# Routing and shared-expert block: ordering of the ScalarE activation stages and the matching event list

A Trainium2 kernel in raw Bass, reviewed for correctness before it was run.

## The reference

~~~python
import numpy as np
import jax
import jax.numpy as jnp
def _softmax(x, axis=-1):
    return jax.nn.softmax(x, axis=axis)
def _gelu(x):
    return jax.nn.gelu(x, approximate=True)
def _silu(x):
    return jax.nn.silu(x)
def _sigmoid(x):
    return jax.nn.sigmoid(x)
def _layernorm(x, axis=-1, eps=1e-05):
    m = jnp.mean(x, axis=axis, keepdims=True)
    v = jnp.var(x, axis=axis, keepdims=True)
    return (x - m) / jnp.sqrt(v + eps)
def _scatter_add(tgt, idx, src, axis=0):
    return tgt.at[idx].add(src)
def _segment_sum(src, seg, n):
    return jax.ops.segment_sum(src, seg, n)
kernel_name = 'mk_decoder_postln_d1_seqx_r8_1b9ce9'
def setup_inputs(seed: int=0):
    np.random.seed(seed)
    _w = jnp.asarray
    def _rec_inputs():
        import jax
        import jax.numpy as jnp
        _rk = jax.random.key(seed)
        x = 7.22e-05 + 1 * jax.random.normal(jax.random.fold_in(_rk, 1), (32, 64, 512), jnp.float32)
        _lenS = 64 - jax.random.randint(jax.random.fold_in(_rk, 7), (32,), 0, max(1, 64 // 4) + 1, jnp.int32)
        _lenS2 = 64 - jax.random.randint(jax.random.fold_in(_rk, 8), (32,), 0, max(1, 64 // 4) + 1, jnp.int32)
        _ctx_4096P = jax.random.normal(jax.random.fold_in(_rk, 11), (32, 16, 512), jnp.float32)
        _ctx_4096c = jax.random.dirichlet(jax.random.fold_in(_rk, 511), 0.3 * jnp.ones((16,), jnp.float32), (32, 64))
        _ctx_4096t = jnp.einsum('bsk,bkd->bsd', _ctx_4096c, _ctx_4096P)
        _ctx_4096t = _ctx_4096t * jax.lax.rsqrt(jnp.mean(jnp.square(_ctx_4096t)) + 1e-12) * 0.953939
        ctx_4096 = 4.13588e-05 + 0.999923 * (_ctx_4096t + 0.3 * jax.random.normal(jax.random.fold_in(_rk, 611), (32, 64, 512), jnp.float32))
        _validS = jnp.arange(64)[None, :] < _lenS[:, None]
        _validS2 = jnp.arange(64)[None, :] < _lenS2[:, None]
        _causal = jnp.tril(jnp.ones((64, 64), dtype=bool))
        mask_BxSxS2_ff1 = jnp.where(jnp.ones((32, 64, 64), dtype=bool), 1.0, 0.0).astype(jnp.float32)
        return (x, ctx_4096, mask_BxSxS2_ff1)
    x, ctx_4096, mask_BxSxS2_ff1 = _rec_inputs()
    def _L0_attn_setup():
        import jax, jax.numpy as jnp
        import numpy as np
        import math
        B, L, D, H = (32, 64, 512, 32)
        HD = D // H
        key = jax.random.key(seed)
        ks = jax.random.split(key, 9)
        s = 1.0 / math.sqrt(D)
        return {'x': jax.random.normal(ks[0], (B, L, D), jnp.float32), 'Wq': jax.random.normal(ks[1], (D, D), jnp.float32) * s, 'bq': jax.random.normal(ks[2], (D,), jnp.float32) * s, 'Wk': jax.random.normal(ks[3], (D, D), jnp.float32) * s, 'bk': jax.random.normal(ks[4], (D,), jnp.float32) * s, 'Wv': jax.random.normal(ks[5], (D, D), jnp.float32) * s, 'bv': jax.random.normal(ks[6], (D,), jnp.float32) * s, 'Wo': jax.random.normal(ks[7], (D, D), jnp.float32) * s, 'bo': jax.random.normal(ks[8], (D,), jnp.float32) * s}
    _L0_attn_all = _L0_attn_setup()
    _L0_attn_in = {k: v for k, v in _L0_attn_all.items() if k in ('Wq', 'bq', 'Wk', 'bk', 'Wv', 'bv', 'Wo', 'bo')}
    del _L0_attn_all
    def _L0_xattn_setup():
        import jax, jax.numpy as jnp
        import numpy as np
        N_Q_HEADS = 32
        N_KV_HEADS = 8
        D_MODEL = 512
        D_K = 128
        D_V = 128
        ROPE_BASE = 10000.0
        def _rope(x):
            d = x.shape[-1]
            s = x.shape[2]
            inv_freq = 1.0 / ROPE_BASE ** (jnp.arange(0, d, 2, dtype=jnp.float32) / d)
            ang = jnp.arange(s, dtype=jnp.float32)[:, None] * inv_freq[None, :]
            cos = jnp.concatenate([jnp.cos(ang), jnp.cos(ang)], axis=-1)[None, None]
            sin = jnp.concatenate([jnp.sin(ang), jnp.sin(ang)], axis=-1)[None, None]
            x1, x2 = (x[..., :d // 2], x[..., d // 2:])
            rot = jnp.concatenate([-x2, x1], axis=-1)
            return x * cos + rot * sin
        key = jax.random.key(seed)
        ks = jax.random.split(key, 8)
        bs, s = (2, 128)
        inp = {'query': jax.random.normal(ks[0], (bs, s, D_MODEL), dtype=jnp.float32), 'key': jax.random.normal(ks[1], (bs, s, D_MODEL), dtype=jnp.float32), 'value': jax.random.normal(ks[2], (bs, s, D_MODEL), dtype=jnp.float32), 'mask': jnp.ones((bs, s, s), dtype=jnp.float32), 'wq': jax.random.normal(ks[3], (D_MODEL, N_Q_HEADS * D_K), dtype=jnp.float32) * 0.02, 'wk': jax.random.normal(ks[4], (D_MODEL, N_KV_HEADS * D_K), dtype=jnp.float32) * 0.02, 'wv': jax.random.normal(ks[5], (D_MODEL, N_KV_HEADS * D_V), dtype=jnp.float32) * 0.02, 'wo': jax.random.normal(ks[6], (N_Q_HEADS * D_V, D_MODEL), dtype=jnp.float32) * 0.02}
        return inp
    _L0_xattn_all = _L0_xattn_setup()
    _L0_xattn_in = {k: v for k, v in _L0_xattn_all.items() if k in ('wq', 'wk', 'wv', 'wo')}
    del _L0_xattn_all
    def _L0_ffn_setup():
        import jax, jax.numpy as jnp
        import numpy as np
        H = 512
        I = 256
        E = 16
        TOPK = 4
        SI = 256
        key = jax.random.key(seed)
        ks = jax.random.split(key, 9)
        s = 0.02
        return {'hidden_states': jax.random.normal(ks[0], (2, 256, H), dtype=jnp.float32), 'gate_w': jax.random.normal(ks[1], (E, H), dtype=jnp.float32) * s, 'bias': jnp.zeros((E,), dtype=jnp.float32), 'Wg': jax.random.normal(ks[2], (E, I, H), dtype=jnp.float32) * s, 'Wu': jax.random.normal(ks[3], (E, I, H), dtype=jnp.float32) * s, 'Wd': jax.random.normal(ks[4], (E, H, I), dtype=jnp.float32) * s, 'Sg': jax.random.normal(ks[5], (SI, H), dtype=jnp.float32) * s, 'Su': jax.random.normal(ks[6], (SI, H), dtype=jnp.float32) * s, 'Sd': jax.random.normal(ks[7], (H, SI), dtype=jnp.float32) * s}
    _L0_ffn_all = _L0_ffn_setup()
    _L0_ffn_in = {k: v for k, v in _L0_ffn_all.items() if k in ('gate_w', 'bias', 'Wg', 'Wu', 'Wd', 'Sg', 'Su', 'Sd')}
    del _L0_ffn_all
    return {'x': x, 'ctx_4096': ctx_4096, 'mask_BxSxS2_ff1': mask_BxSxS2_ff1, 'L0_attn_Wq': _L0_attn_in['Wq'], 'L0_attn_bq': _L0_attn_in['bq'], 'L0_attn_Wk': _L0_attn_in['Wk'], 'L0_attn_bk': _L0_attn_in['bk'], 'L0_attn_Wv': _L0_attn_in['Wv'], 'L0_attn_bv': _L0_attn_in['bv'], 'L0_attn_Wo': _L0_attn_in['Wo'], 'L0_attn_bo': _L0_attn_in['bo'], 'L0_xattn_wq': _L0_xattn_in['wq'], 'L0_xattn_wk': _L0_xattn_in['wk'], 'L0_xattn_wv': _L0_xattn_in['wv'], 'L0_xattn_wo': _L0_xattn_in['wo'], 'L0_ffn_gate_w': _L0_ffn_in['gate_w'], 'L0_ffn_bias': _L0_ffn_in['bias'], 'L0_ffn_Wg': _L0_ffn_in['Wg'], 'L0_ffn_Wu': _L0_ffn_in['Wu'], 'L0_ffn_Wd': _L0_ffn_in['Wd'], 'L0_ffn_Sg': _L0_ffn_in['Sg'], 'L0_ffn_Su': _L0_ffn_in['Su'], 'L0_ffn_Sd': _L0_ffn_in['Sd']}
def reference(x, ctx_4096, mask_BxSxS2_ff1, L0_attn_Wq, L0_attn_bq, L0_attn_Wk, L0_attn_bk, L0_attn_Wv, L0_attn_bv, L0_attn_Wo, L0_attn_bo, L0_xattn_wq, L0_xattn_wk, L0_xattn_wv, L0_xattn_wo, L0_ffn_gate_w, L0_ffn_bias, L0_ffn_Wg, L0_ffn_Wu, L0_ffn_Wd, L0_ffn_Sg, L0_ffn_Su, L0_ffn_Sd):
    import jax
    import jax.numpy as jnp
    def _L0_attn_ref(x, Wq, bq, Wk, bk, Wv, bv, Wo, bo):
        import jax, jax.numpy as jnp
        import numpy as np
        import math
        B, L, D, H = (32, 64, 512, 32)
        HD = D // H
        b, l, d = x.shape
        h, hd = (H, HD)
        q = (x @ Wq.T + bq).reshape(b, l, h, hd).transpose(0, 2, 1, 3)
        k = (x @ Wk.T + bk).reshape(b, l, h, hd).transpose(0, 2, 1, 3)
        v = (x @ Wv.T + bv).reshape(b, l, h, hd).transpose(0, 2, 1, 3)
        scores = jnp.einsum('bhqd,bhkd->bhqk', q, k) / math.sqrt(hd)
        causal = jnp.tril(jnp.ones((l, l), bool))
        scores = jnp.where(causal, scores, -jnp.inf)
        att = jax.nn.softmax(scores, axis=-1)
        out = jnp.einsum('bhqk,bhkd->bhqd', att, v)
        out = out.transpose(0, 2, 1, 3).reshape(b, l, d)
        return out @ Wo.T + bo
    def _L0_xattn_ref(query, key, value, mask, wq, wk, wv, wo):
        import jax, jax.numpy as jnp
        import numpy as np
        N_Q_HEADS = 32
        N_KV_HEADS = 8
        D_MODEL = 512
        D_K = 128
        D_V = 128
        ROPE_BASE = 10000.0
        def _rope(x):
            d = x.shape[-1]
            s = x.shape[2]
            inv_freq = 1.0 / ROPE_BASE ** (jnp.arange(0, d, 2, dtype=jnp.float32) / d)
            ang = jnp.arange(s, dtype=jnp.float32)[:, None] * inv_freq[None, :]
            cos = jnp.concatenate([jnp.cos(ang), jnp.cos(ang)], axis=-1)[None, None]
            sin = jnp.concatenate([jnp.sin(ang), jnp.sin(ang)], axis=-1)[None, None]
            x1, x2 = (x[..., :d // 2], x[..., d // 2:])
            rot = jnp.concatenate([-x2, x1], axis=-1)
            return x * cos + rot * sin
        bs, s, _ = query.shape
        g = N_Q_HEADS // N_KV_HEADS
        q = (query @ wq).reshape(bs, s, N_Q_HEADS, D_K).transpose(0, 2, 1, 3)
        k = (key @ wk).reshape(bs, s, N_KV_HEADS, D_K).transpose(0, 2, 1, 3)
        v = (value @ wv).reshape(bs, s, N_KV_HEADS, D_V).transpose(0, 2, 1, 3)
        q = _rope(q)
        k = _rope(k)
        scale = jnp.sqrt(jnp.float32(D_K))
        qg = q.reshape(bs, N_KV_HEADS, g, s, D_K)
        scores = jnp.einsum('bhgqd,bhkd->bhgqk', qg, k) / scale
        masked = jnp.where(mask[:, None, None].astype(bool), scores, -1000000000.0)
        w = jax.nn.softmax(masked, axis=-1)
        out = jnp.einsum('bhgqk,bhkd->bhgqd', w, v)
        out = out.reshape(bs, N_Q_HEADS, s, D_V).transpose(0, 2, 1, 3).reshape(bs, s, N_Q_HEADS * D_V)
        return out @ wo
    def _L0_ffn_ref(hidden_states, gate_w, bias, Wg, Wu, Wd, Sg, Su, Sd):
        import jax, jax.numpy as jnp
        import numpy as np
        H = 512
        I = 256
        E = 16
        TOPK = 4
        SI = 256
        orig_shape = hidden_states.shape
        x = hidden_states.reshape(-1, orig_shape[-1])
        scores = jax.nn.sigmoid(x @ gate_w.T) + bias
        topk_w, topk_idx = jax.lax.top_k(scores, TOPK)
        topk_w = topk_w / (jnp.sum(topk_w, axis=-1, keepdims=True) + 1e-20)
        cw = jnp.sum(jax.nn.one_hot(topk_idx, E, dtype=x.dtype) * topk_w[..., None], axis=1)
        g = jnp.einsum('th,eih->eti', x, Wg)
        u = jnp.einsum('th,eih->eti', x, Wu)
        z = jax.nn.silu(g) * u
        zw = z * cw.T[:, :, None]
        out = jnp.einsum('eti,ehi->th', zw, Wd)
        out = out + jax.nn.silu(x @ Sg.T) * (x @ Su.T) @ Sd.T
        return out.reshape(orig_shape)
    x = _layernorm(x + _L0_attn_ref(x, L0_attn_Wq, L0_attn_bq, L0_attn_Wk, L0_attn_bk, L0_attn_Wv, L0_attn_bv, L0_attn_Wo, L0_attn_bo), axis=-1)
    x = _layernorm(x + _L0_xattn_ref(x, ctx_4096, ctx_4096, mask_BxSxS2_ff1, L0_xattn_wq, L0_xattn_wk, L0_xattn_wv, L0_xattn_wo), axis=-1)
    x = _layernorm(x + _L0_ffn_ref(x, L0_ffn_gate_w, L0_ffn_bias, L0_ffn_Wg, L0_ffn_Wu, L0_ffn_Wd, L0_ffn_Sg, L0_ffn_Su, L0_ffn_Sd), axis=-1)
    return x
_drawn_inputs = setup_inputs
def setup_inputs(seed=0):
    import zlib
    import numpy as np
    out = dict(_drawn_inputs(seed))
    spreads = {'L0_ffn_bias': (0.0, 0.531)}
    factors = {'L0_attn_bq': 5.375,
     'L0_attn_bk': 8.0,
     'L0_xattn_wq': 2.867,
     'L0_xattn_wk': 2.872,
     'L0_ffn_gate_w': 4.333,
     'L0_ffn_Wg': 3.305,
     'L0_ffn_Wu': 3.248,
     'L0_ffn_Wd': 3.241}
    for name, (base, spread) in spreads.items():
        noise = np.random.default_rng([zlib.crc32(name.encode()), seed]).standard_normal(out[name].shape)
        drawn = base * np.exp(spread * noise) if base else spread * noise
        out[name] = jnp.asarray(drawn.astype(out[name].dtype))
    for name, factor in factors.items():
        out[name] = (out[name] * factor).astype(out[name].dtype)
    return out
~~~

## The kernel before

This version deadlocked:

~~~text
DeadlockException: Deadlock detected!
simulate(): machine quiescent with 41 timeline(s) still parked — deadlock:
  core 0 I-21362: parked on SemWait { wait: SyncWait { sync_type: semaphore, id: 158, ant_name: Some("ro_act"), wait_mode: sem_ge_imm, wait_value: Some(8), wait_reg: None }, receive_overhead_ns: 8 }
  core 0 I-21430: parked on SemWait { wait: SyncWait { sync_type: semaphore, id: 157, ant_name: Some("ro_pe"), wait_mode: sem_ge_imm, wait_value: Some(10), wait_reg: None }, receive_overhead_ns: 8 }
  core 0 I-21432: parked on DeviceAcquire { device: Engine { engine: Activation, component: WAIT_STAGE }, role: OTHER, parts: DeviceParts { mask: 65535, mode: 0 } }
  core 0 I-21651: parked on SemWait { wait: SyncWait { sync_type: semaphore, id: 158, ant_name: Some("ro_act"), wait_mode: sem_ge_imm, wait_value: Some(9), wait_reg: None }, receive_overhead_ns: 11 }
  core 0 I-22184: parked on DeviceAcquire { device: Engine { engine: PE, component: WAIT_STAGE }, role: OTHER, parts: DeviceParts { mask: 65535, mode: 0 } }
  core 0 I-22184: parked on SemWait { wait: SyncWait { sync_type: semaphore, id: 159, ant_name: Some("ro_dve"), wait_mode: sem_ge_imm, wait_value: Some(12), wait_reg: None }, receive_overhead_ns: 29 }
  core 0 I-22185: parked on DeviceAcquire { device: Engine { engine: PE, component: WAIT_STAGE }, role: OTHER, parts: DeviceParts { mask: 65535, mode: 0 } }
[cut]
~~~

Parts that the change does not touch are left out, as marked.

~~~python
import concourse.bass as bass
from concourse import mybir
from contextlib import ExitStack
F32, F16, BF16, U32 = mybir.dt.float32, mybir.dt.float16, mybir.dt.bfloat16, mybir.dt.uint32
ALU, ACT, AX = mybir.AluOpType, mybir.ActivationFunctionType, mybir.AxisListType
B, S, D = 32, 64, 512
T = B * S
P = 128
NT = T // P
TQ = 4
NQ = NT // TQ
QT = TQ * P
KD = D // P
H1, HD1 = 32, 16
HG = P // HD1
H2, HKV, HD2 = 32, 8, 128
GQ = H2 // HKV
NE, TOPK, FI = 16, 4, 256
IB = FI // P
ST = P
PICKS = T * TOPK
NTILES = 80
assert NTILES >= (PICKS + NE * (ST - 1)) // ST
COLS = NTILES + 4
RING = 4
DUMMY = 5
EW = KD * 2 * FI + IB * D
EPS = 1e-5
WS = 64.0
OS = 64.0
BIG = 3.0e38
ROUND = 1.5 * 2.0 ** 23
ROOT = float(0x5F3759DF)
# ... lines 34 to 71 left out
def build(nc, x, xT, cT, maskf, wqT, wkT, wvT, b3, woT, bo, xwq, xwk, xwv, xwo,
# ... lines 73 to 75 left out
    with top:
        def sb(name, shape, dt=F32, where=top):
            return where.enter_context(nc.sbuf_tensor(name, shape, dt))
        def sem(name):
            return top.enter_context(nc.semaphore(name))
        bank = [top.enter_context(nc.psum_tensor(f"bank{n}", [P, 512], F32)) for n in range(8)]
# ... lines 82 to 93 left out
        FRONT, OUTW = KD * (GQ + 2) * HD2, GQ * D
# ... lines 95 to 218 left out
        def self_attention(prefetch_ctx, next_front, next_out, next_keys, next_values, ln):
            NG, FW = H1 // HG, 3 * P
            VW = HD1 + 1
            with ExitStack() as ctx:
# ... lines 223 to 246 left out
                SB, PTB, PVB = [bank[2], bank[3]], [bank[4], bank[5]], [bank[6], bank[7]]
# ... lines 248 to 250 left out
                PE = Timeline(sem("sa_pe"), events(["k", "pt0", "pt1", "q", "pt2", "pt3", "s0", "s1", "pv0", "pv1", "oT", "v",
                                                    "s2", "s3", "w0", "w1", "w2", "w3"]), NG,
                              ["pt0", "pt1", "pt2", "pt3", "pv0", "pv1", "oT", "w0", "w1", "w2", "w3"])
                AC = Timeline(sem("sa_act"), events(["kh", "pe0", "pe1", "ke", "ko", "qh", "pe2", "pe3", "ex0", "oh", "vh", "ex1",
                                                     "vb", "ex2", "ex3"], [(3, "pe3", ["wfh"]), (3, "vh", ["wvh"]), (0, "ex3", ["woh"])]), NG,
                              ["pe0", "pe1", "pe2", "pe3", "oh"])
                DV = Timeline(sem("sa_dve"), events(["kl", "pl0", "pl1", "ql", "pl2", "pl3", "mx0", "sb0", "mx1", "rc0", "no0", "rc1", "no1",
# ... lines 258 to 260 left out
                PO = Timeline(sem("sa_pool"), events(["vb"]), NG)
# ... lines 262 to 303 left out
                KQ, V = slice(0, 2 * P), slice(2 * P, 3 * P)
# ... lines 305 to 712 left out
        def cross_attention(cs, sn, s_cn, s_ro, PE, ln, after, xs_rows):
            NG = HKV
            FW = GQ * HD2 + 2 * HD2
            with ExitStack() as ctx:
# ... lines 717 to 720 left out
                NR = 1 + GQ
                x0 = [b(f"x0_{r}", [P, QT]) for r in range(3)]
                xs = [b(f"xs_{r}", [P, QT]) for r in range(3)]
                CH = EW // 2
                rawc, chunk_h, chunk_l = b("rawc", [P, CH]), b("chunk_h", [P, CH], F16), b("chunk_l", [P, CH], F16)
                s_cr, s_cw, s_xr = sem("xa_s_cr"), sem("xa_s_cw"), sem("xa_s_xr")
                rows_h, rows_l = (z.bitcast(F16).rearrange("p (t n) -> p t n", t=TQ)
                                  for z in (raw_out[:, IB * D:2 * IB * D], raw_front[:, KD * 2 * FI:FRONT]))
                rr = [b(f"rr_{r}", [P, QT]) for r in range(2)]
                rkh, rkl = b("rkh", [P, 2 * TQ, S], F16), b("rkl", [P, 2 * TQ, S], F16)
# ... lines 731 to 737 left out
                SB, PTB, PVB = [bank[2], bank[3]], [bank[4], bank[5]], [bank[6], bank[7], bank[4], bank[5]]
# ... lines 739 to 742 left out
                AC = Timeline(sem("xa_act"), events(["r0", "r1", "h0", "r2", "pe0", "pe1", "h1", "r3", "h2", "r4", "hi0", "hi1",
# ... lines 744 to 746 left out
                DV = Timeline(sem("xa_dve"), events(["cm0", "cm1", "l0", "cm2", "pl0", "pl1", "l1", "cm3", "l2",
# ... lines 748 to 751 left out
                PO = Timeline(sem("xa_pool"), events([f"{n}{r}" for r in range(NR) for n in ("sm", "ra")] + ["nm"]), NG)
# ... lines 753 to 764 left out
                def _(sp):
# ... lines 766 to 786 left out
                    for i in range(NG):
# ... lines 788 to 791 left out
                        for q in range(NQ):
                            if q == 1:
# ... lines 794 to 797 left out
                                else:
                                    sp.dma_start(blocks(raw_out, IB)(D), sd.rearrange("(k p) n -> p k n", p=P)).then_inc(s_ro, 16)
                            sp.wait_ge(DV.sem, DV.value("cl", Step(i, q)))
                            met(sp)
# ... lines 802 to 1126 left out
                        st, alone = Step(i, q), first and q == 0
                        if q == 0:
                            pe.wait_ge(DV.sem, DV.value("wfl", st, 1))
                        tok = slice(q * QT, (q + 1) * QT)
                        skipped = {2: ("pt0", "pt1"), 4: ("pv0", "pv1", "pv2", "pv3")} if alone else {}
                        for r in range(1 if alone else 0, NR):
                            if r == 1 and alone:
                                ln.wait(pe, ln.AC, "cp0.3")
                            if r == 1 and first and q:
                                ln.wait(pe, ln.DV, f"lo{q}.3")
                            if r == 3 and not alone:
                                back_p(st)
                            gbank(pe, f"r{r}", st)
                            o = home_of(r, st)
                            c = GQ * HD2 if r == 0 else (r - 1) * HD2
                            ah, al = (ch, cl) if r == 0 else (xh, xl)
                            PE.mark(three_pass(pe, o[:, :], [(wf_h[:, k, c:c + P], wf_l[:, k, c:c + P], ah[:, k, tok],
                                                              al[:, k, tok]) for k in range(KD)]), f"r{r}", st, skipped.get(r, ()))
                        if not alone:
                            back_pv(st)
                        o = gbank(pe, "v", st)
                        c = (GQ + 1) * HD2
                        for t in range(TQ - 1 if alone else 0, TQ):
                            tk = slice(q * QT + t * P, q * QT + (t + 1) * P)
                            mm = three_pass(pe, o[:, t * P:(t + 1) * P],
                                            [(ch[:, k, tk], cl[:, k, tk], wf_h[:, k, c:c + P], wf_l[:, k, c:c + P])
                                             for k in range(KD)])
                        PE.mark(mm, "v", st, ("w0", "w1") if alone else ())
                        if not alone:
                            back_out(st, (0, 1))
                        if alone:
                            pe.wait_ge(DV.sem, DV.value("cm1", st))
                        if first and q < 3:
                            for t in range(TQ):
                                if q:
                                    pe.wait_ge(DV.sem, DV.value(f"lo{(t + 2) % 4}", st))
                                ln.turn_whole(pe, 1 + q, t, bank[4 + t])
                        if i == NG - 1 and q == 3:
                            for t in range(TQ):
                                pe.wait_ge(DV.sem, DV.value(f"lo{(t + 2) % 4}", st))
                                after.turn_whole(pe, 0, t, bank[4 + t])
                        scores(st, 0)
                        scores(st, 1, ("w2", "w3") if alone else ())
                        if not alone:
                            back_out(st, (2, 3))
                    for i in range(NG):
                        for q in range(NQ):
                            step(i, q, i == 0)
                    st = Step(None, 0)
                    for t, n in enumerate((2, 3, 0, 1)):
                        pe.wait_ge(DV.sem, DV.value(("mn0", "mn1", "w2", "w3")[t], st, 1))
                        after.turn_whole(pe, 1, t, bank[n])
                    after.wait(pe, after.DV, "lo0.3")
                    back_p(st)
                    back_pv(st)
                    after.wait(pe, after.DV, "lo1.3")
                    back_out(st)
                    for t, n in enumerate((2, 3, 6, 7)):
                        after.turn_whole(pe, 2, t, bank[n])
        class MoeBuffers:
            pass
        def moe_buffers(where):
            def b(name, shape, dt=F32):
                return sb("moe_" + name, shape, dt, where)
            m = MoeBuffers()
            m.ring, m.s_w = b("ring", [P, RING * 2 * EW], F16), sem("moe_w")
            m.rows = b("rows", [P, 4, 2 * D], F16)
            m.xth = [b(f"xth{p}", [P, KD, ST], F16) for p in range(2)]
            m.xtl = [b(f"xtl{p}", [P, KD, ST], F16) for p in range(2)]
            m.list = b("list", [P, COLS], U32)
            m.bias, m.count, m.count_h = b("bias", [P, NE]), b("count", [P, P]), b("count_h", [P, P], F16)
            m.limits, m.spare = b("limits", [P, T // ST]), b("spare", [P, COLS + DUMMY])
            m.tok_no = b("tok_no", [P, NT])
            m.below, m.ones, m.lower = b("below", [P, NE, NE]), b("ones", [P, P], F16), b("lower", [P, P], F16)
            m.place = b("place", [1, NTILES + 1], U32)
            m.need, m.free = b("need", [1, NTILES + 2], U32), b("free", [1, NE], U32)
            m.to = b("to", [P, COLS + DUMMY], U32)
            m.w4 = b("w4", [P, NT, TOPK])
            return m
        def expert_weights(sp, m, e):
            sp.dma_start(m.ring[:, (e % RING) * 2 * EW:(e % RING + 1) * 2 * EW], ews[e * P:(e + 1) * P, :]).then_inc(m.s_w, 16)
        def gather_rows(pool, m, column, slot, s_rows):
            pool.indirect_dma_start(m.rows[:, slot, :], None, xs[:, :], bass.IndirectOffsetOnAxis(column, 0)).then_inc(s_rows, 16)
        def turn_rows(pe, m, slot, high, low):
            for part, o in enumerate((high, low)):
                for k in range(KD):
                    mm = pe.matmul(o[:, k * P:(k + 1) * P], m.rows[:, slot, part * D + k * P:part * D + (k + 1) * P], identh[:, :],
                                   start=True, stop=True)
            return mm
        def route_and_shared(m, ln):
            with ExitStack() as ctx:
                def b(name, shape, dt=F32):
                    return sb("ro_" + name, shape, dt, ctx)
                bi, io, ioh, lim, bel = m.bias, m.count, m.count_h, m.limits, m.below
                sg = b("sg", [P, NT, NE])
                warm = b("warm", [P, 1])
                top8, idx, idf = b("top8", [P, NT, 8]), b("idx", [P, NT, 8], U32), b("idf", [P, NT, 8])
                tot, rt = b("tot", [P, NT]), b("rt", [P, NT])
                pick = b("pick", [P, TOPK, NT, NE])
                where = b("where", [P, TOPK, NT, NE])
                chosen = b("chosen", [P, NT, NE], F16)
                more, till, start, end = b("more", [P, NE, T // ST]), b("till", [P, NE]), b("start", [P, NE]), b("end", [P, NE])
                prior, past, own = b("prior", [P, NE, NE]), b("past", [1, NTILES + 2, NE]), b("own", [1, NTILES + 2])
                third = b("third", [1, NTILES + 2])
                slotf, col, row = b("slotf", [P, TOPK, NT]), b("col", [P, TOPK, NT]), b("row", [P, TOPK, NT])
                filled, empty, later = b("filled", [P, COLS]), b("empty", [P, COLS]), b("later", [P, TOPK - 1, COLS])
                NR, NB = 8, 4
                PLACES = TOPK * NT // NR
                at_row, at_col = ([b(f"{w}{n}", [P, NR, c], F16) for n in range(NB)] for w, c in (("at_row", P), ("at_col", COLS)))
                def halves(x):
                    return x.rearrange("p (t n) -> p t n", t=TQ)
                rows_h = {2: halves(m.rows[:, 2:4, :].rearrange("p h n -> p (h n)")), 3: halves(m.rows[:, 0:2, :].rearrange("p h n -> p (h n)"))}
                rows_l = {2: halves(raw_front[:, 0:1024].bitcast(F16)), 3: halves(raw_front[:, 1024:2048].bitcast(F16))}
                sgl = raw_front[:, 2048:3072].rearrange("p (n t) -> p n t", n=IB)
                z, zh, zl = (w[:, IB * D:2 * IB * D].rearrange("p (n t) -> p n t", n=IB) for w in (raw_out, out_h, out_l))
                wf_h, wf_l = (blocks(w, KD)(2 * FI) for w in (front_h, front_l))
                wo_h, wo_l = (blocks(w, IB)(D) for w in (out_h, out_l))
                down = slice(0, IB * D)
                s_v, s_x, s_rows, s_c = (sem("ro_" + n) for n in ("v", "x", "rows", "c"))
                N0 = Step(None, 0)
                CONSTANTS = 9
                def quad(name, q, n):
                    return [f"{name}{q}.{k}" for k in range(n)]
                def several(name, *n):
                    return [f"{name}{k}" for k in n]
                assert PLACES == 8
                PE = Timeline(sem("ro_pe"), [], 0,
                              ["logits"] + quad("gu", 0, IB) + ["counts"] + quad("gu", 1, IB) + quad("y", 0, TQ) + several("place", 0, 1, 2, 3)
                              + quad("y", 1, TQ) + several("place", 4, 5, 6, 7) + quad("gu", 2, IB) + quad("y", 2, TQ) + quad("gu", 3, IB)
                              + ["turn"] + quad("y", 3, TQ))
                shared_act = [f"{w}{q}.{n}" for q in range(NQ) for n in range(IB) for w in ("si", "zh")]
                AC = Timeline(sem("ro_act"), [], 0, ["sig", "down"] + shared_act + ["xh0", "xh1"])
                DV = Timeline(sem("ro_dve"), [], 0,
                              ["chosen"] + quad("z", 0, IB) + ["slots", "down"] + several("at", 0, 1, 2, 3) + quad("z", 1, IB) + quad("y", 0, TQ)
                              + several("at", 4, 5) + ["y1.0", "y1.1"] + several("at", 6, 7) + ["y1.2", "y1.3", "list"] + quad("z", 2, IB)
                              + quad("y", 2, TQ) + quad("z", 3, IB) + ["xl0", "xl1"] + quad("y", 3, TQ))
                PO = Timeline(sem("ro_pool"), [], 0, [x for q in range(NQ) for x in quad("zl", q, IB)])
                block = ctx.enter_context(nc.Block())
                def wait(eng, tl_, name):
                    eng.wait_ge(tl_.sem, tl_.value(name, N0))
                @block.sync
                def _(sp):
                    sp.dma_start(m.bias[:, :], gbias.rearrange("(a n) -> a n", a=1).to_broadcast([P, NE])).then_inc(s_c, 16)
                    for dst, src in ((m.count, iota), (m.count_h, iotah), (m.ones, ones), (m.lower, lower), (m.limits, limits),
                                     (m.tok_no, tokno), (m.spare, spare)):
                        sp.dma_start(dst[:, :], src).then_inc(s_c, 16)
                    sp.dma_start(m.below[:, :, :], below).then_inc(s_c, 16)
                    for q in (2, 3):
                        rows = xs[q * QT:(q + 1) * QT, :].rearrange("(t p) n -> p t n", p=P)
                        ln.wait(sp, ln.PO, f"lo{q}.3")
                        sp.dma_start(rows[:, :, 0:D], rows_h[q]).then_inc(s_x, 16)
                        sp.dma_start(rows[:, :, D:2 * D], rows_l[q]).then_inc(s_x, 16)
                    for e in range(RING):
                        expert_weights(sp, m, e)
                    sp.wait_ge(s_x, 64)
                @block.gpsimd
                def _(pool):
                    def low_parts(q):
                        for n in range(IB):
                            wait(pool, AC, f"zh{q}.{n}")
                            if q:
                                wait(pool, PE, f"y{q - 1}.3")
                            PO.mark(pool.tensor_tensor(zl[:, n, :], z[:, n, :], zh[:, n, :], ALU.subtract), f"zl{q}.{n}", N0)
                    for c in (2, 3):
                        for t in range(TQ):
                            ln.rows_on_pool(pool, c, t, rows_h[c], rows_l[c])
                    low_parts(0)
                    low_parts(1)
                    pool.wait_ge(s_x, 64)
                    wait(pool, DV, "list")
                    for t in range(2):
                        gather_rows(pool, m, m.list[:, t:t + 1], t, s_rows)
                    low_parts(2)
                    low_parts(3)
                    pool.wait_ge(s_rows, 32)
                @block.scalar
                def _(act):
                    def shared(q):
                        for n in range(IB):
                            wait(act, PE, f"gu{q}.{n}")
                            if q:
                                wait(act, DV, f"z{q - 1}.{n}")
                            AC.mark(act.activation(sgl[:, n, :], bank[2 + 2 * n][:, :], ACT.Silu, scale=1 / WS), f"si{q}.{n}", N0)
                            wait(act, DV, f"z{q}.{n}")
                            if q:
                                wait(act, PE, f"y{q - 1}.3")
                            AC.mark(act.activation(zh[:, n, :], z[:, n, :], ACT.Copy), f"zh{q}.{n}", N0)
                    for t in range(TQ):
                        ln.high(act, 2, t, bank[(2, 3, 6, 7)[t]])
                    ln.root(act, 3, 1)
                    ln.norm(act, 3, ln.DV, "sh3")
                    for t in range(TQ):
                        ln.high(act, 3, t, bank[4 + t])
                    act.activation(warm[:, :], eps[:, :], ACT.Exp)
                    wait(act, PE, "logits")
                    AC.mark(act.activation(sg[:, :, :].rearrange("p t e -> p (t e)"), bank[0][:, 0:NT * NE], ACT.Exp,
                                           scale=-1 / WS), "sig", N0)
                    AC.mark(act.activation(out_h[:, down], raw_out[:, down], ACT.Copy, scale=WS), "down", N0)
                    for q in range(NQ):
                        shared(q)
                    wait(act, PE, "turn")
                    for t in range(2):
                        AC.mark(act.activation(m.xth[t][:, :, :].rearrange("p k t -> p (k t)"), bank[4 + t][:, :], ACT.Copy), f"xh{t}", N0)
                @block.vector
                def _(dve):
                    n_ = [0]
                    def then(i):
                        n_[0] += 1
                        i.then_inc(s_v, 1)
                        dve.wait_ge(s_v, n_[0])
                    def products(q):
                        for n in range(IB):
                            wait(dve, AC, f"si{q}.{n}")
                            if q:
                                wait(dve, PO, f"zl{q - 1}.{n}")
                            DV.mark(dve.scalar_tensor_tensor(z[:, n, :], bank[3 + 2 * n][:, :], OS / WS, sgl[:, n, :],
                                                             ALU.mult, ALU.mult), f"z{q}.{n}", N0)
                    def locate(*groups):
                        for g in groups:
                            if g >= NB:
                                wait(dve, PE, f"place{g - NB}")
                            for n in range(NR):
                                j, t = (g * NR + n) // NT, (g * NR + n) % NT
                                dve.tensor_scalar(at_col[g % NB][:, n, :], ioh[:, 0:COLS], col[:, j, t:t + 1], m.tok_no[:, t:t + 1],
                                                  ALU.is_equal, ALU.mult)
                                i = dve.tensor_scalar(at_row[g % NB][:, n, :], ioh[:, :], row[:, j, t:t + 1], None, ALU.is_equal)
                            DV.mark(i, f"at{g}", N0)
                    def add(q, ts=range(TQ)):
                        for t in ts:
                            wait(dve, PE, f"y{q}.{t}")
                            DV.mark(dve.scalar_tensor_tensor(acc[:, q * TQ + t, :], bank[6 + t % 2][:, :], 1 / (WS * OS),
                                                             acc[:, q * TQ + t, :], ALU.mult, ALU.add), f"y{q}.{t}", N0)
                    def floor_of_quotient(out, x, d):
                        then(dve.tensor_scalar(out, x, 1 / d, -(d - 1) / (2 * d), ALU.mult, ALU.add))
                        then(dve.tensor_scalar(out, out, ROUND, None, ALU.add))
                        then(dve.tensor_scalar(out, out, ROUND, None, ALU.subtract))
                    tall = [P, NT, NE]
                    ln.statistics(dve, 3, range(TQ))
                    ln.aggregate(dve, 3)
                    ln.low(dve, 2, 0, bank[2])
                    ln.inverse(dve, 3, 1)
                    for t in range(1, TQ):
                        ln.low(dve, 2, t, bank[(2, 3, 6, 7)[t]])
                    for t in range(TQ):
                        ln.low(dve, 3, t, bank[4 + t])
                    dve.wait_ge(s_c, 16 * CONSTANTS)
                    wait(dve, AC, "sig")
                    then(dve.tensor_scalar(sg[:, :, :], sg[:, :, :], 1.0, None, ALU.add))
                    then(dve.reciprocal(sg[:, :, :], sg[:, :, :]))
                    then(dve.tensor_tensor(sg[:, :, :], sg[:, :, :], bi[:, :].rearrange("p (a e) -> p a e", a=1)
                                           .to_broadcast(tall), ALU.add))
                    for t in range(NT):
                        i = dve.max(top8[:, t, :], sg[:, t, :])
                    then(i)
                    for t in range(NT):
                        i = dve.max_index(idx[:, t, :], top8[:, t, :], sg[:, t, :])
                    then(i)
                    then(dve.tensor_copy(idf[:, :, :], idx[:, :, :]))
                    for j in range(TOPK):
                        i = dve.tensor_tensor(pick[:, j, :, :], io[:, 0:NE].rearrange("p (a e) -> p a e", a=1).to_broadcast(tall),
                                              idf[:, :, j:j + 1].to_broadcast(tall), ALU.is_equal)
                    then(i)
                    for j in range(2):
                        i = dve.tensor_tensor(where[:, j, :, :], pick[:, 2 * j, :, :], pick[:, 2 * j + 1, :, :], ALU.add)
                    then(i)
                    DV.mark(dve.tensor_tensor(chosen[:, :, :], where[:, 0, :, :], where[:, 1, :, :], ALU.add), "chosen", N0)
                    products(0)
                    wait(dve, PE, "counts")
                    ex = bank[1][:, NT * NE:(NT + 1) * NE].rearrange("p (e a) -> p e a", a=1).to_broadcast([P, NE, T // ST])
                    then(dve.tensor_tensor(more[:, :, :], ex, lim[:, :].rearrange("p (a k) -> p a k", a=1)
                                           .to_broadcast([P, NE, T // ST]), ALU.is_gt))
                    then(dve.tensor_reduce(till[:, :], more[:, :, :], AX.X, ALU.add))
                    then(dve.tensor_tensor(prior[:, :, :], bel[:, :, :], till[:, :].rearrange("p (a e) -> p a e", a=1)
                                           .to_broadcast([P, NE, NE]), ALU.mult))
                    then(dve.tensor_reduce(start[:, :], prior[:, :, :], AX.X, ALU.add))
                    dve.tensor_tensor(end[:, :], start[:, :], till[:, :], ALU.add)
                    then(dve.tensor_scalar(start[:, :], start[:, :], float(ST), None, ALU.mult))
                    then(dve.tensor_tensor(sg[:, :, :], bank[1][:, 0:NT * NE].rearrange("p (t e) -> p t e", e=NE),
                                           start[:, :].rearrange("p (a e) -> p a e", a=1).to_broadcast(tall), ALU.add))
                    for j in range(TOPK):
                        i = dve.tensor_tensor(where[:, j, :, :], pick[:, j, :, :], sg[:, :, :], ALU.mult)
                    then(i)
                    then(dve.tensor_reduce(slotf[:, :, :].rearrange("p j t -> p (j t)"),
                                           where[:, :, :, :].rearrange("p j t e -> p (j t) e"), AX.X, ALU.add))
                    floor_of_quotient(col[:, :, :], slotf[:, :, :], P)
                    DV.mark(dve.scalar_tensor_tensor(row[:, :, :].rearrange("p j t -> p (j t)"), col[:, :, :].rearrange("p j t -> p (j t)"),
                                                     -float(P), slotf[:, :, :].rearrange("p j t -> p (j t)"),
                                                     ALU.mult, ALU.add), "slots", N0)
                    wait(dve, AC, "down")
                    DV.mark(dve.scalar_tensor_tensor(out_l[:, down], raw_out[:, down], WS, out_h[:, down], ALU.mult, ALU.subtract), "down", N0)
                    wait(dve, DV, "slots")
                    locate(0, 1, 2, 3)
                    products(1)
                    add(0)
                    locate(4, 5)
                    add(1, (0, 1))
                    locate(6, 7)
                    add(1, (2, 3))
                    wait(dve, PE, f"place{PLACES - 1}")
                    found = bank[0][:, 0:TOPK * COLS].rearrange("p (j c) -> p j c", j=TOPK)
                    then(dve.tensor_reduce(filled[:, :], bank[0][:, 0:TOPK * COLS].rearrange("p (j c) -> p c j", j=TOPK), AX.X, ALU.add))
                    DV.mark(dve.tensor_scalar(m.list[:, :], filled[:, :], -1.0, 0.0, ALU.add, ALU.max), "list", N0)
                    products(2)
                    wide = [1, NTILES + 2, NE]
                    then(dve.tensor_tensor(past[:, :, :], io[0:1, 0:NTILES + 2].rearrange("p (n a) -> p n a", a=1).to_broadcast(wide),
                                           end[0:1, :].rearrange("p (a e) -> p a e", a=1).to_broadcast(wide), ALU.is_ge))
                    then(dve.tensor_reduce(own[:, :], past[:, :, :], AX.X, ALU.add))
                    then(dve.tensor_scalar(own[:, :], own[:, :], float(NE - 1), None, ALU.min))
                    dve.tensor_scalar(m.need[:, :], own[:, :], 16.0, 16.0, ALU.mult, ALU.add)
                    dve.tensor_scalar(m.free[:, :], end[0:1, :], 4.0, 19.0, ALU.mult, ALU.add)
                    floor_of_quotient(third[:, :], own[:, :], RING)
                    then(dve.scalar_tensor_tensor(own[:, :], third[:, :], -float(RING), own[:, :], ALU.mult, ALU.add))
                    dve.memset(m.place[:, 0:1], 0)
                    dve.tensor_scalar(m.place[:, 1:], own[:, 0:NTILES], 2.0 * EW, None, ALU.mult)
# ... lines 1441 to 1462 left out
                def _(pe):
# ... lines 1464 to 1478 left out
                    def front(q):
                        tok = slice(q * QT, (q + 1) * QT)
                        for n in range(IB):
                            if q:
                                wait(pe, DV, f"z{q - 1}.{n}")
# ... lines 1484 to 1489 left out
                    def back(q):
# ... lines 1491 to 1493 left out
                        for t in range(TQ):
# ... lines 1495 to 1500 left out
                            tok = slice(t * P, (t + 1) * P)
                            PE.mark(three_pass(pe, bank[6 + t % 2][:, :], [(zh[:, n, tok], zl[:, n, tok], wo_h[:, n, :], wo_l[:, n, :])
                                                                           for n in range(IB)]), f"y{q}.{t}", N0)
                    pe.wait_ge(s_gate_v, 2)
                    logits(range(8))
# ... lines 1506 to 1539 left out
        def experts(m):
            U = 4
            NR = NTILES // U
            with ExitStack() as ctx:
                def b(name, shape, dt=F32):
                    return sb("mo_" + name, shape, dt, ctx)
                sg, z = ([b(f"{n}{j}", [P, FI]) for j in range(2)] for n in ("sg", "z"))
                zh, zl = ([b(f"{n}{j}", [P, IB, P], F16) for j in range(2)] for n in ("zh", "zl"))
                yo = [b(f"yo{j}", [P, D]) for j in range(U)]
                cols, rows_to = ([b(f"{n}{j}", [P, 1], U32) for j in range(U)] for n in ("cols", "rows_to"))
                s_rows, s_yo = ([sem(f"mo_s_{n}{j}") for j in range(U)] for n in ("rows", "yo"))
                s_zero = sem("mo_zero")
                XH, XL, GU, ZT, Y = bank[0], bank[1], [bank[2], bank[3]], [bank[4], bank[5]], [bank[6], bank[7]]
                def per_step(names, odd):
                    return [(q, n) for q in range(U) for n in names if n != "y" or q % 2 == odd]
                PE = Timeline(sem("mo_pe"), events(["gu", "turn", "y", "zt"], steps=U), NR, ["y"], U)
                AC = Timeline(sem("mo_act"), per_step(["si", "xh", "y", "zh"], 1), NR, [], U)
                DV = Timeline(sem("mo_dve"), per_step(["z", "xl", "y", "zl"], 0), NR, ["y"], U)
                PO = Timeline(sem("mo_pool"), events(["cols", "to"], steps=U), NR, ["to"], U)
# ... lines 1559 to 1608 left out
                def _(act):
                    AC.start(act)
                    for i in range(NR):
                        for q in range(U):
                            st, par = Step(i, q), q % 2
                            act.wait_ge(PE.sem, PE.value("gu", st))
                            AC.mark(act.activation(sg[par][:, :], GU[par][:, 0:FI], ACT.Silu, scale=1 / WS), "si", st)
                            loaded = act.value_load(m.need[0:1, bass.ds(i * U + q + 2, 1)], min_val=16, max_val=16 * NE)
                            act.wait_ge(m.s_w, loaded)
# ... lines 1618 to 1624 left out
                            act.wait_ge(PE.sem, PE.value("zt", st))
                            AC.mark(act.activation(zh[par][:, :, :].rearrange("p n t -> p (n t)"), ZT[par][:, 0:FI], ACT.Copy), "zh", st)
                @block.vector
                def _(dve):
                    for t in yo + [zh[1], zl[1]]:
                        i_ = dve.memset(t[:], 0.0)
                    i_.then_inc(s_zero, 1)
# ... lines 1632 to 1636 left out
                    for i in range(NR):
                        for q in range(U):
                            st, par = Step(i, q), q % 2
                            dve.wait_ge(AC.sem, AC.value("si", st))
                            DV.mark(dve.scalar_tensor_tensor(z[par][:, :], GU[par][:, FI:2 * FI], OS / WS, sg[par][:, :], ALU.mult, ALU.mult),
                                    "z", st)
                            dve.wait_ge(PE.sem, PE.value("turn", st))
                            DV.mark(dve.tensor_copy(m.xtl[par][:, :, :].rearrange("p k t -> p (k t)"), XL[:, :]), "xl", st)
                            if out_of(st) is DV:
                                out_rows(st, i)
                            dve.wait_ge(AC.sem, AC.value("zh", st))
                            DV.mark(dve.tensor_tensor(zl[par][:, :, :].rearrange("p n t -> p (n t)"), ZT[par][:, 0:FI],
                                                      zh[par][:, :, :].rearrange("p n t -> p (n t)"), ALU.subtract), "zl", st)
                    out_rows(Step(None, 0), None)
                @block.tensor
                def _(pe):
# ... lines 1653 to 1664 left out
                    def down(st, w):
                        par, c = (st.q + 1) % 2, KD * 2 * FI
                        pe.wait_ge(AC.sem, AC.value("zh", st, 1))
                        pe.wait_ge(DV.sem, DV.value("zl", st, 1))
                        PE.mark(three_pass(pe, Y[par][:, :], [(zh[par][:, n, :], zl[par][:, n, :], w[:, c + n * D:c + (n + 1) * D],
                                                               w[:, EW + c + n * D:EW + c + (n + 1) * D]) for n in range(IB)]), "y", st)
                    def turn_z(st):
                        par = st.q % 2
                        pe.wait_ge(DV.sem, DV.value("z", st))
                        for n in range(IB):
                            mm = pe.transpose(ZT[par][:, n * P:(n + 1) * P], z[par][:, n * P:(n + 1) * P], ident[:, :])
                        PE.mark(mm, "zt", st)
# ... lines 1677 to 1696 left out
        def combine_and_normalise(m):
            with ExitStack() as ctx:
# ... lines 1699 to 1705 left out
                DV = Timeline(sem("co_dve"), events(["add0", "stats", "add1", "agg", "add2", "inv", "norm"]), NQ, ["stats", "agg", "inv", "norm"])
                AC = Timeline(sem("co_act"), events(["part0", "part1", "sqrt"]), NQ, ["sqrt"])
                PO = Timeline(sem("co_pool"), events(["sum"]), NQ)
# ... lines 1709 to 1866 left out
def kernel(**inputs):
# ... lines 1868 to 1877 left out
    arrays = {
# ... lines 1879 to 1889 left out
        "ew": np.concatenate([
            np.concatenate([f["L0_ffn_Wg"].transpose(0, 2, 1), f["L0_ffn_Wu"].transpose(0, 2, 1)], axis=2)
            .reshape(NE, KD, P, 2 * FI).transpose(0, 2, 1, 3).reshape(NE * P, KD * 2 * FI),
            f["L0_ffn_Wd"].transpose(0, 2, 1).reshape(NE, IB, P, D).transpose(0, 2, 1, 3).reshape(NE * P, IB * D)], axis=1),
        "causal": np.where(np.arange(S)[None, :] <= pos[:, None], np.float32(0.0), np.float32(-1e30)).astype(np.float32),
        "cosT": np.concatenate([cos, cos]).astype(np.float32),
# ... lines 1896 to 1909 left out
    for name, a in arrays.items():
        a = np.ascontiguousarray(a)
        given[f"in_{name}"] = a
        args.append(nc.dram_tensor(f"in_{name}", a.shape, mybir.dt.from_np(a.dtype), kind="ExternalInput").ap())
    args.append(nc.dram_tensor("scratch_x", (T, 2 * D), F16, kind="Internal").ap())
    args.append(nc.dram_tensor("scratch_y", (PICKS + (COLS + DUMMY) * P, D), F32, kind="Internal").ap())
    args.append(nc.dram_tensor("scratch_w", (NE * P, 2 * EW), F16, kind="Internal").ap())
    out = nc.dram_tensor("out_0", (T, D), F32, kind="ExternalOutput").ap()
# ... lines 1918 to 1921 left out
~~~

## The change

For each quarter of the tokens, the shared expert runs on ScalarE as a Silu of the gate product and then a rounding of the gated product to its fp16 high part. The edit runs both Silu stages of a quarter first and both roundings after them, so that VectorE can form both halves of `z` before ScalarE waits for the previous quarter's down projection. The `shared_act` list is reordered in the same way, so the counts on `ro_act` keep matching the instructions.

~~~diff
--- before.py
+++ after.py
@@ -1253,9 +1253,9 @@
                 PE = Timeline(sem("ro_pe"), [], 0,
                               ["logits"] + quad("gu", 0, IB) + ["counts"] + quad("gu", 1, IB) + quad("y", 0, TQ) + several("place", 0, 1, 2, 3)
                               + quad("y", 1, TQ) + several("place", 4, 5, 6, 7) + quad("gu", 2, IB) + quad("y", 2, TQ) + quad("gu", 3, IB)
                               + ["turn"] + quad("y", 3, TQ))
-                shared_act = [f"{w}{q}.{n}" for q in range(NQ) for n in range(IB) for w in ("si", "zh")]
+                shared_act = [f"{w}{q}.{n}" for q in range(NQ) for w in ("si", "zh") for n in range(IB)]
                 AC = Timeline(sem("ro_act"), [], 0, ["sig", "down"] + shared_act + ["xh0", "xh1"])
                 DV = Timeline(sem("ro_dve"), [], 0,
                               ["chosen"] + quad("z", 0, IB) + ["slots", "down"] + several("at", 0, 1, 2, 3) + quad("z", 1, IB) + quad("y", 0, TQ)
                               + several("at", 4, 5) + ["y1.0", "y1.1"] + several("at", 6, 7) + ["y1.2", "y1.3", "list"] + quad("z", 2, IB)
@@ -1306,8 +1306,9 @@
                             wait(act, PE, f"gu{q}.{n}")
                             if q:
                                 wait(act, DV, f"z{q - 1}.{n}")
                             AC.mark(act.activation(sgl[:, n, :], bank[2 + 2 * n][:, :], ACT.Silu, scale=1 / WS), f"si{q}.{n}", N0)
+                        for n in range(IB):
                             wait(act, DV, f"z{q}.{n}")
                             if q:
                                 wait(act, PE, f"y{q - 1}.3")
                             AC.mark(act.activation(zh[:, n, :], z[:, n, :], ACT.Copy), f"zh{q}.{n}", N0)
~~~

## The check

The check is the build for the chip, then a run in the instruction-level simulator with its race detector on. The run must end, and the outputs must be finite and agree with the reference within bounds. The ways it can end:

A. it passes
B. a data race: two accesses to the same memory (SBUF, PSUM or DRAM) that nothing orders, a PSUM bank conflict among them
C. a semaphore race: a wait that different increments can meet, or an increment or clear that is not ordered with a wait and can change what the wait sees
D. deadlock or hang: instructions wait on each other for ever, whether the build finds the cycle, the simulator stops, or the run times out
E. NaN or inf turns up in an output or on the way
F. wrong values: finite, but they differ from the reference by more than the check allows
G. a read of memory that was never written or still holds another tile's data, or an access out of bounds
H. the build refuses the kernel: no space, an operand or instruction that the hardware rules do not allow, or a check of the builder such as low-precision accumulation
I. the chip stops the program with an error

## The review, before the run

**The old cycle, from the counts.** In `ro_pe`, event 10 is `y0.3`. In `ro_dve`, event 12 is `y0.0`. In the old `ro_act`, event 8 is `zh1.0` and event 9 is `si1.1`.
- ScalarE stood before `zh1.0`, waiting for `y0.3`.
- PE stood before `y0.2`, waiting for VectorE's `y0.0` to free bank 6.
- VectorE stood in `products(1)`, waiting for `si1.1`, which ScalarE issues only after `zh1.0`.

With both `si1.n` ahead of `zh1.0`, VectorE gets `z1.0` and `z1.1`, reaches `add(0)`, and frees banks 6 and 7. `y0.3` then completes and `zh1.0` starts.

**Counts.** The new list gives `sig` 1, `down` 2, `si0.0` 3, `si0.1` 4, `zh0.0` 5, `zh0.1` 6, `si1.0` 7, `si1.1` 8, `zh1.0` 9, `zh1.1` 10, and so on. `shared(q)` now emits si, si, zh, zh, which agrees for all four quarters. Every visible wait on `ro_act` goes through `value(name)`, so no literal is stale.

**Remaining cycles, quarter by quarter.**
- q=0: `si0.1` needs only `gu0.1`, and PE issues that before anything that needs `zh0`.
- q=1: PE runs `y0`, then `place0..3`, which need `at0..3`; VectorE has those before `z1`. `at4` and `at5` need `place0` and `place1`, which PE issues before `y1`. `y1.2` needs VectorE's `y1.0`, which follows `at5`. `at6` and `at7` need `place2` and `place3`. `place4..7` follow `y1.3`, and `list` waits for `place7`. No cycle.
- q=2: `zh2` waits for `y1.3`, which PE finishes before `gu2`.
- q=3: `z3` needs `zl2`. Pool does that after the gather, which needs `list`, already marked. `zh3` waits for `y2.3`, which PE finishes before `gu3`. `turn` comes before `y3` on PE, and `xl0`/`xl1` come before `y3` on VectorE. No cycle.

**Buffers, now that si runs ahead of zh.**
- `sgl[:, n, :]`: read by `z{q-1}.n`; the next Silu keeps `wait(act, DV, f"z{q - 1}.{n}")`. Safe.
- `z[:, n, :]`: read by ScalarE's `zh` and Pool's `zl`. VectorE waits for `zl{q - 1}.{n}`, and Pool waited for `zh` before it. Safe.
- `zh`: read by PE and Pool; its rewrite waits for `y{q - 1}.3`. PE's operand wait on `zl` should also order Pool's read, but the start of `back` is not shown.
- `zl`: Pool waits for `y{q - 1}.3` before the rewrite. Safe.
- `acc`: `add(q)` updates it after `y{q}.t`, behind Pool's earlier row work. Safe.

**PSUM.** The PSUM page of the Trainium skill says that two engines on one bank and quadrant collide, even when both only read. The new overlap is `si{q}.1` on bank 4 against `z{q}.0` on bank 3, which are different banks. The next `gu` into banks 2 to 5 waits for `z{q-1}.n`, which follows that bank pair's Silu. The groups in bank 0 run one after another, so a later `start` clears only bits of finished sums.

**DMA.** `s_x` gets four increments of 16 and is waited on at 64 before the gather reuses `m.rows`. `s_c` gets nine, and `CONSTANTS` is 9. `s_rows` gets two, and Pool waits at 32.

**Numerics.** No operand, scale or dtype changes. Token numbers up to 2048 are exact in fp16, and `1 / (WS * OS)` undoes both scales.

**Least trusted place.** The code past the old stopping point did not run in the previous version: `zh1` onward, the interleaved `place`/`y1` section, `turn`, and the experts. The waits inside `back` and `turn` are partly hidden. A hidden wait that relied on `si{q}.1` implying `zh{q}.0` would now be too weak, but none of the visible waits does.

A 0.74, B 0.07, C 0.02, D 0.08, E 0.01, F 0.05, G 0.02, H 0.005, I 0.005.

Forecast: A

## The result

The version failed with a semaphore race.

~~~text
SemaphoreRace: PE (I-26153) waits for semaphore $152 moe_w >= 32, which can be met by SP (I-21318) (incremented it to 16), SP (I-21319) (incremented it to 32) and also by SP (I-21320) (incremented it to 48), SP (I-21321) (incremented it to 64): on hardware the wait may pass after either.
~~~

## The repair

A later version passed the same check. Against the failing version:

~~~diff
--- before.py
+++ after.py
@@ -1270,21 +1270,23 @@
                     for dst, src in ((m.count, iota), (m.count_h, iotah), (m.ones, ones), (m.lower, lower), (m.limits, limits),
                                      (m.tok_no, tokno), (m.spare, spare)):
                         sp.dma_start(dst[:, :], src).then_inc(s_c, 16)
                     sp.dma_start(m.below[:, :, :], below).then_inc(s_c, 16)
                     for q in (2, 3):
                         rows = xs[q * QT:(q + 1) * QT, :].rearrange("(t p) n -> p t n", p=P)
                         ln.wait(sp, ln.PO, f"lo{q}.3")
                         sp.dma_start(rows[:, :, 0:D], rows_h[q]).then_inc(s_x, 16)
                         sp.dma_start(rows[:, :, D:2 * D], rows_l[q]).then_inc(s_x, 16)
+                    sp.wait_ge(s_x, 64)
                     for e in range(RING):
+                        if e:
+                            sp.wait_ge(m.s_w, 16 * e)
                         expert_weights(sp, m, e)
-                    sp.wait_ge(s_x, 64)
                 @block.gpsimd
                 def _(pool):
                     def low_parts(q):
                         for n in range(IB):
                             wait(pool, AC, f"zh{q}.{n}")
                             if q:
                                 wait(pool, PE, f"y{q - 1}.3")
                             PO.mark(pool.tensor_tensor(zl[:, n, :], z[:, n, :], zh[:, n, :], ALU.subtract), f"zl{q}.{n}", N0)
                     for c in (2, 3):
~~~

## Why

**The fault is in lines the edit did not touch.** The sync program of `route_and_shared` runs `for e in range(RING): expert_weights(sp, m, e)` with `RING = 4`. Each call starts one DMA into its own slot of `m.ring` and ends in `.then_inc(m.s_w, 16)`. No wait stands between the four, so all four can be in flight on the one semaphore, `moe_w`.

**The consumers can wait for less than the total.** VectorE computes `m.need` as `own * 16 + 16`, which is 16 for expert 0, 32 for expert 1, 48 for expert 2 and 64 for expert 3. In `experts`, ScalarE loads one of these values and runs `act.wait_ge(m.s_w, loaded)`. PE's wait is among the omitted lines. The tool shows it as `moe_w >= 32`, the value this formula gives for expert 1. The threshold is meant to say that loads 0 and 1 have landed.

**The count cannot say that.** The message names four consecutive SP instructions, I-21318 to I-21321, which take the semaphore to 16, 32, 48 and 64. They fit the four calls of the loop. In the simulated order the second brings it to 32. Nothing makes loads 2 and 3 add their increments after loads 0 and 1, so they can help meet 32 as well. That is the tool's "may pass after either".

**Why it shows up now.** The previous version has the same loop. Its run stopped with instructions parked on `ro_act`, `ro_pe` and `ro_dve`, and reported only the deadlock. The edit to `shared` and `shared_act` has nothing to do with `moe_w`. The repair is printed against the failing version and leaves that edit in place, and the repaired version passes, so the new stage order does end the deadlock.

**What the repair does.** `if e: sp.wait_ge(m.s_w, 16 * e)` before each later load is the cure. Load 1 starts only at 16, load 2 at 32 and load 3 at 48. Before load `e` starts, every earlier load has delivered its full increment, so each step of 16 belongs to exactly one load. A wait for 32 can then pass only after loads 0 and 1 have landed. This is real ordering and does not merely silence the check. Its price is that the four loads no longer overlap.

Moving `sp.wait_ge(s_x, 64)` ahead of the loop orders nothing on `moe_w`. Pool has its own wait on `s_x` at 64. By the code, the move only delays the weight loads until the row stores have landed. The repair without this move was not run.

One semaphore per ring slot would also keep the counts apart, but the waits built on `m.need` would have to change with it. That was not run.

**What is not settled.** PE's wait and the refills of the ring in `experts` are left out above, so I-26153 cannot be tied to a trip. Nothing shown explains why the tool named 32 and not an earlier wait for 16. ScalarE's wait takes its value from `m.need`, and at 16, 32 or 48 it has the same weakness in the failing version, but the message names only PE.

## On a chip

Harm is possible: the skill's DMA page says the engines of one DMA add their increments independently, and reports stale data on trn2 when two DMAs in flight shared a semaphore. Here eight engines that had finished all four loads would already give 32 while the other eight had posted nothing, and PE could multiply by old bytes in part of expert 1's slot. The loads are issued well before `experts` reads them, and nothing shown measures whether that window is ever hit.

## The review in hindsight

The step that went wrong is the paragraph headed "DMA". It checks `s_x`, `s_c` and `s_rows`, all waited on at their full totals of 64, 144 and 32, and leaves out `m.s_w`. Of the four DMA semaphores that the printed part of the block increments, that is the one waited on, in `experts`, below its total while several DMAs can be in flight. Matching totals on the other three say nothing about it.

The printed code shows the difference. `expert_weights` adds 16 to `m.s_w` and is called four times with no wait between the calls. `m.need` starts at 16 and rises by 16 per expert, and `act.wait_ge(m.s_w, loaded)` uses a value loaded from it with `min_val=16`. Asking which loads can make up a count of 32 answers itself: any of the four.

The review named "the experts" among the code that had not yet run, but looked there only for hidden waits that relied on the old stage order. It then gave C 0.02.

Its main analysis was right. The old cycle, the new counts and the order of buffer reuse are consistent with the repaired version, which passes with this edit unchanged.

## What to carry to other kernels

For every semaphore that several DMAs increment, compare each waited value with the total of all the DMAs that may have been issued by then. Where the wait is for less, ask what keeps a later DMA's increments from counting towards it. Issue order on one queue does not; look for a wait on the earlier DMA's full increment before the next DMA is issued, or for a semaphore for each one in flight. When a change ends a deadlock, review the code past the old stopping point as new code, because the earlier run may have reported nothing about it.
